# A change to a kernel

A Trainium2 kernel in raw Bass. Each change is traced through the code before it is run; then its result is given, and at the end why.

## The inputs

From the reference program:

~~~python
kernel_name = 'mk_macaron_d1_jaxref_r4_932f1e'
_drawn_inputs = setup_inputs
def setup_inputs(seed: int=0):
    np.random.seed(seed)
    _w = jnp.asarray
    def _L0_attn_setup():
        import jax, jax.numpy as jnp
        from jax import lax
        import numpy as np
        INPUT_DIM, STATE_DIM, CONV_K, EXPAND = (256, 16, 4, 2)
        INNER = INPUT_DIM * EXPAND
        BATCH, SEQ = (2, 512)
        key = jax.random.key(seed)
        ks = jax.random.split(key, 6)
        x = jax.random.normal(ks[0], (BATCH, SEQ, INPUT_DIM), jnp.float32)
        W_in = jax.random.normal(ks[1], (2 * INNER, INPUT_DIM), jnp.float32) * 0.02
        conv_w = jax.random.normal(ks[2], (INNER, 1, CONV_K), jnp.float32) * 0.1
        conv_b = jnp.zeros((INNER,), jnp.float32)
        A_log = jax.random.normal(ks[3], (INNER, STATE_DIM), jnp.float32)
        D = jnp.ones((INNER,), jnp.float32)
        W_out = jax.random.normal(ks[4], (INPUT_DIM, INNER), jnp.float32) * 0.02
        return {'x': x, 'W_in': W_in, 'conv_w': conv_w, 'conv_b': conv_b, 'A_log': A_log, 'D': D, 'W_out': W_out}
    _L0_attn_in = _L0_attn_setup()
    def _L0_ffn_setup():
        import jax, jax.numpy as jnp
        import numpy as np
        SINKHORN_ITERS = 8
        TEMPERATURE = 1.0
        EPS = 1e-06
        def sinkhorn(t):
            t = jnp.log(jnp.clip(t, EPS)) / TEMPERATURE
            for _ in range(SINKHORN_ITERS):
                t = t - jax.nn.logsumexp(t, axis=-2, keepdims=True)
                t = t - jax.nn.logsumexp(t, axis=-1, keepdims=True)
            return jnp.exp(t)
        key = jax.random.key(seed)
        k1, k2, k3 = jax.random.split(key, 3)
        B, N, D, E = (4, 1024, 256, 8)
        x = jax.random.normal(k1, (B, N, D), dtype=jnp.float32)
        gate_w = jax.random.normal(k2, (D, E), dtype=jnp.float32) * D ** (-0.5)
        experts = jax.random.normal(k3, (E, D, D), dtype=jnp.float32) * D ** (-0.5)
        return {'x': x, 'gate_w': gate_w, 'experts': experts}
    _L0_ffn_in = _L0_ffn_setup()
    _d = {'L0_attn_x': _L0_attn_in['x'], 'L0_attn_W_in': _L0_attn_in['W_in'], 'L0_attn_conv_w': _L0_attn_in['conv_w'], 'L0_attn_conv_b': _L0_attn_in['conv_b'], 'L0_attn_A_log': _L0_attn_in['A_log'], 'L0_attn_D': _L0_attn_in['D'], 'L0_attn_W_out': _L0_attn_in['W_out'], 'L0_ffn_gate_w': _L0_ffn_in['gate_w'], 'L0_ffn_experts': _L0_ffn_in['experts']}
    _x0 = _d['L0_attn_x']
    _d['L0_attn_x'] = jax.random.normal(jax.random.fold_in(jax.random.key(seed), 1), (8, 2048, 256), dtype=_x0.dtype)
    del _x0
    return _d
def setup_inputs(seed=0):
    import zlib
    import numpy as np
    out = dict(_drawn_inputs(seed))
    spreads = {'L0_attn_conv_b': (0.0, 0.1), 'L0_attn_D': (1.0, 0.592)}
    factors = {'L0_attn_A_log': 7.58}
    for name, (base, spread) in spreads.items():
        noise = np.random.default_rng([zlib.crc32(name.encode()), seed]).standard_normal(out[name].shape)
        drawn = base * np.exp(spread * noise) if base else spread * noise
        out[name] = jnp.asarray(drawn.astype(out[name].dtype))
    for name, factor in factors.items():
        out[name] = (out[name] * factor).astype(out[name].dtype)
    return out
~~~

## The kernel

This version passes the check below. Parts that the changes do not touch are left out, as marked.

~~~python
from contextlib import ExitStack
import numpy as np
import concourse.bass as bass
from concourse import mybir
ALU = mybir.AluOpType
ACT = mybir.ActivationFunctionType
F32 = mybir.dt.float32
BF16 = mybir.dt.bfloat16
I32 = mybir.dt.int32
U32 = mybir.dt.uint32
AX = mybir.AxisListType
P = 128
NB = 8
NT = 2048
D = 256
KD = D // P
T = NT // P
E = 8
M = NT // E
NH = M // P
SL = E * NH
R = NB * E
YR = E * (M + 1)
# ... lines 24 to 28 left out
CH = 512
# ... lines 30 to 34 left out
def count(value):
    return max(value, 0) if isinstance(value, int) else value
def constants(nc, g, w, ctx):
    def sb(name, shape, dt=F32):
        return ctx.enter_context(nc.sbuf_tensor(name, shape, dt))
    g.ident = sb("ident", [P, P])
# ... lines 41 to 53 left out
    g.slot_gate = sb("slot_gate", [P, NB, SL])
    g.token_row = sb("token_row", [P, NB, T], I32)
    g.passed_dve, g.passed_pool, g.passed_sp = (
        ctx.enter_context(nc.semaphore(n)) for n in ("passed_dve", "passed_pool", "passed_sp"))
    with ExitStack() as c2:
# ... lines 59 to 66 left out
        def _(pool):
# ... lines 68 to 82 left out
        def _(sp):
# ... lines 84 to 96 left out
        def _(act):
# ... lines 98 to 102 left out
def route(nc, g, x, tag):
    x_in = x.rearrange("b (p t) d -> b p t d", t=T)
    xn_out = g.normed.rearrange("(b p t) d -> b p t d", p=P, t=T)
    with ExitStack() as ctx:
        def sb(name, shape, dt=F32):
            return ctx.enter_context(nc.sbuf_tensor(f"{name}_{tag}", shape, dt))
        def sem(name):
            return nc.alloc_semaphore(f"{name}_{tag}")
# ... lines 111 to 120 left out
def logits_stage(nc, g, x_in, xn_out, probs, tag, ctx):
    def sb(name, shape, dt=F32):
        return ctx.enter_context(nc.sbuf_tensor(f"{name}_{tag}", shape, dt))
    def sem(name):
        return nc.alloc_semaphore(f"{name}_{tag}")
# ... lines 126 to 128 left out
    WHEN, LAG = 3, 2
# ... lines 130 to 136 left out
    turned = [sb(f"turned{i}", [P, 2, KD, P]) for i in range(NB4)]
    ps_turn = [ctx.enter_context(nc.psum_tensor(f"ps_turn{i}_{tag}", [P, CH], F32)) for i in range(NB4)]
    ps_logit = [ctx.enter_context(nc.psum_tensor(f"ps_logit{u}_{tag}", [P, CH], F32)) for u in range(2)]
# ... lines 140 to 146 left out
        sem(n) for n in ("eps_set", "stats_done", "moments_done", "std_done", "rstd_done", "shift_done"))
    normed, turns_done, logits_done, probs_done = (
        sem(n) for n in ("normed", "turns_done", "logits_done", "probs_done"))
# ... lines 150 to 152 left out
    def _(sp):
# ... lines 154 to 159 left out
        def load_over(b, u, turn):
            sp.wait_ge(row_out[u], turn * 16)
            sp.sem_inc(g.passed_sp, 1)
# ... lines 163 to 177 left out
    def _(dve):
        def copy(b, i):
            dve.wait_ge(turns_done, b * G2 + i + 1)
            dve.wait_ge(logits_done, count(b * G2 + i - NB4 + 1))
            nc.vector.tensor_copy(turned[i % NB4][:].rearrange("p t k n -> p (t k n)"),
                                  ps_turn[i % NB4][:]).then_inc(turned_copied[0], 1)
# ... lines 184 to 189 left out
        def turn(it):
            for u in range(U):
                b, i = it * U + u, u % 2
                first = isinstance(b, int) and b == 0
                for t in range(T):
                    if t == 0:
                        dve.wait_ge(row_in[u], (it + 1) * 16)
                    nc.vector.bn_stats(stats[i][:, t, :], rows_[u][:, t, :]).then_inc(stats_done, 1)
                    if not first and t % 4 == WHEN:
                        copy(b - 1, t // 4 * 2)
                dve.wait_ge(stats_done, (b + 1) * T)
                dve.sem_inc(g.passed_dve, 1)
                for t in range(T):
                    nc.vector.bn_aggr(moments[i][:, t, :], stats[i][:, t, :]).then_inc(moments_done, 1)
                dve.wait_ge(std_done, b + 1)
                nc.vector.reciprocal(rstd[i][:], std[i][:]).then_inc(rstd_done, 1)
                dve.wait_ge(rstd_done, b + 1)
                nc.vector.scalar_tensor_tensor(shift[i][:], moments[i][:, :, 0], -1.0, rstd[i][:],
                                               ALU.mult, ALU.mult).then_inc(shift_done, 1)
                if not first:
                    clip(b - 1, 1 - i)
# ... lines 211 to 216 left out
    def _(act):
        def copy(b, i):
            act.wait_ge(turns_done, b * G2 + i + 1)
            act.wait_ge(logits_done, count(b * G2 + i - NB4 + 1))
            nc.scalar.copy(turned[i % NB4][:].rearrange("p t k n -> p (t k n)"),
                           ps_turn[i % NB4][:]).then_inc(turned_copied[1], 1)
        def turn(it):
            for u in range(U):
                b, i = it * U + u, u % 2
                act.wait_ge(moments_done, (b + 1) * T)
                nc.scalar.activation(std[i][:], moments[i][:, :, 1], ACT.Sqrt, bias=eps[:, 0:1]
                                     ).then_inc(std_done, 1)
                act.wait_ge(shift_done, b + 1)
                for t in range(T):
                    nc.scalar.activation(rows_[u][:, t, :], rows_[u][:, t, :], ACT.Identity,
                                         bias=shift[i][:, t:t + 1], scale=rstd[i][:, t:t + 1]
                                         ).then_inc(normed, 1)
                    if t % 4 == 2 and t > 4:
                        copy(b, t // 4 * 2 - 1)
                copy(b, G2 - 1)
# ... lines 237 to 239 left out
    def _(pe):
        def transpose(b, u, i):
            pe.wait_ge(normed, b * T + 2 * i + 2)
            pe.wait_ge(turned_copied[i % 2], count(b * (G2 // 2) + i // 2 - NB4 // 2 + 1))
            for t in (2 * i, 2 * i + 1):
                for k in range(KD):
                    c = (t % 2) * KD + k
                    mm = nc.tensor.transpose(ps_turn[i % NB4][:, c * P:(c + 1) * P],
                                             rows_[u][:, t, k * P:(k + 1) * P], g.ident[:])
            mm.then_inc(turns_done, 1)
        def logit(b, u, i):
            pe.wait_ge(turned_copied[i % 2], b * (G2 // 2) + i // 2 + 1)
            if i == 0:
                pe.wait_ge(probs_done, count(b - 1))
            for t in (2 * i, 2 * i + 1):
                for k in range(KD):
                    mm = nc.tensor.matmul(ps_logit[u % 2][:, t * E:(t + 1) * E], turned[i % NB4][:, t % 2, k, :],
                                          g.gate_w[:, k, :], start=(k == 0), stop=(k == KD - 1))
            mm.then_inc(logits_done, 1)
        def turn(it):
            for u in range(U):
                b = it * U + u
                for i in range(G2 + LAG):
                    if i < G2:
                        transpose(b, u, i)
                    if i >= LAG:
                        logit(b, u, i - LAG)
        turns(pe, turn)
def sinkhorn_stage(nc, g, probs, tag, outer, ctx):
    def sb(name, shape, dt=F32, c=ctx):
        return c.enter_context(nc.sbuf_tensor(f"{name}_{tag}", shape, dt))
    def sem(name):
        return nc.alloc_semaphore(f"{name}_{tag}")
# ... lines 273 to 280 left out
    scaled = sb("scaled", [P, T * NB, E])
    weighted = sb("weighted", [P, T, R])
    ps_sum = ctx.enter_context(nc.psum_tensor(f"ps_sum_{tag}", [P, CH], F32))
    ps_rows = [ctx.enter_context(nc.psum_tensor(f"ps_rows{i}_{tag}", [P, CH], F32)) for i in range(4)]
    weighted_done, sums_done, c_done, scaled_done, token_sums_done, r_done, gates_done, turned, copied, half_moved = (
        sem(n) for n in ("weighted", "expert_sums", "expert_scale", "scaled", "token_sums", "token_scale",
# ... lines 287 to 290 left out
    def _(dve):
        nc.vector.memset(r[:], 1.0).then_inc(r_done, 1)
        for i in range(ITERS):
# ... lines 294 to 308 left out
            nc.vector.tensor_reduce(token_sum[:], scaled[:], AX.X, ALU.add).then_inc(token_sums_done, 1)
# ... lines 310 to 315 left out
        for i in range(4):
            dve.wait_ge(turned, 4 * (i + 1))
            for h, half in ((1, second), (0, rows)):
                nc.vector.tensor_copy(half[0:R, :].rearrange("r (p t) -> r t p", t=T)[:, 4 * i:4 * i + 4, :],
                                      ps_rows[i][0:R, :].rearrange("r (t p) -> r t p", p=P)[:, :, h * HP:(h + 1) * HP]
                                      ).then_inc(copied, 1)
    @block.sync
    def _(sp):
        sp.wait_ge(copied, 8)
# ... lines 325 to 327 left out
    def _(pe):
# ... lines 329 to 334 left out
        for t in range(T):
            nc.tensor.transpose(ps_rows[t // 4][0:R, (t % 4) * P:(t % 4 + 1) * P], weighted[:, t, :],
                                g.ident[:]).then_inc(turned, 1)
    return rows
def top_stage(nc, g, rows, tag, ctx):
    def sb(name, shape, dt=F32):
        return ctx.enter_context(nc.sbuf_tensor(f"{name}_{tag}", shape, dt))
    def sem(name):
        return nc.alloc_semaphore(f"{name}_{tag}")
# ... lines 344 to 351 left out
    merged_i = [sb(f"merged_i{i}", [R, M]) for i in range(2)]
    above, equal, swap, gap = (sb(n, [R, M]) for n in ("above", "equal", "swap", "gap"))
    half_turned, half_copied, mirrored, merge_step = (
        sem(n) for n in ("half_turned", "half_copied", "mirrored", "merge_step"))
# ... lines 356 to 370 left out
        sem(n) for n in ("maxed", "indexed", "replaced", "idx_converted", "slots_turned",
                         "tokens_copied", "index_step", "gates_copied2"))
    part_built, part_used, merged = sem("part_built"), sem("part_used"), sem("merged")
    ps_mirror = ctx.enter_context(nc.psum_tensor(f"ps_mirror_{tag}", [P, 2 * M], F32))
    FINAL = (M.bit_length() - 1) % 2
    block = ctx.enter_context(nc.Block())
    @block.gpsimd
    def _(pool):
# ... lines 379 to 383 left out
    def _(dve):
        for k in range(M // 8):
# ... lines 386 to 391 left out
            if k + 1 < M // 8:
                dve.wait_ge(indexed, k + 1)
                nc.vector.match_replace(rows[:], vals[:, s], rows[:], -1.0).then_inc(replaced, 1)
        dve.wait_ge(indexed, M // 8)
# ... lines 396 to 406 left out
        def exchange(xv, xi, yv, yi, high, low, shape):
# ... lines 408 to 415 left out
            merge(nc.vector.tensor_tensor(sw, sw, ab, ALU.add))
            merge(nc.vector.tensor_tensor(gp, gp, sw, ALU.mult))
            steps = [nc.vector.tensor_tensor(high[1], xi, gp, ALU.add)]
# ... lines 419 to 422 left out
        merge(nc.vector.tensor_scalar(merged_i[1][:], ps_mirror[0:R, M:2 * M], float(NT // 2), None, ALU.add))
        dve.wait_ge(idx_conv, 1)
        exchange(vals[0:R, :], idx_f[0:R, :], ps_mirror[0:R, 0:M], merged_i[1][:],
                 (merged_v[0][:], merged_i[0][:]), None, lambda buf: buf[:])
        now, d = 0, M // 2
# ... lines 428 to 435 left out
        dve.sem_inc(merged, 1)
# ... lines 437 to 451 left out
        nc.vector.tensor_tensor(g.slot_token[:], token_f[:].rearrange("p (b e) h -> p b (e h)", b=NB),
                                g.token_base[:].unsqueeze(2).to_broadcast([P, NB, SL]), ALU.add)
# ... lines 454 to 467 left out
        step(nc.vector.scalar_tensor_tensor(key[:], ranks, float(E),
                                            g.expert_of[:].unsqueeze(2).to_broadcast([P, R, T]),
                                            ALU.mult, ALU.add))
        step(nc.vector.scalar_tensor_tensor(key[:], ranks, 0.0, key[:], ALU.is_gt, ALU.mult))
        step(nc.vector.tensor_reduce(won[:], key[:].rearrange("p (b e) t -> p b t e", e=E), AX.X, ALU.max))
        nc.vector.tensor_copy(g.token_row[:], won[:])
    @block.scalar
    def _(act):
        act.wait_ge(moved, 2)
        nc.scalar.mul(g.slot_gate[:].rearrange("p b (e h) -> p (b e) h", h=NH),
                      ps_v[:, 0:R * NH].rearrange("p (h r) -> p r h", h=NH), 0.5).then_inc(gate_copied, 1)
    @block.tensor
    def _(pe):
        pe.wait_ge(mirror_made, 2)
        pe.wait_ge(idx_conv, 1)
        for q, src in enumerate((vals, idx_f)):
            for h in range(NH):
                nc.tensor.transpose(ps_half[:, (q * NH + h) * P:(q * NH + h + 1) * P], src[:, h * P:(h + 1) * P], g.ident[:]).then_inc(half_turned, 1)
        for q in range(2):
            for h in range(NH):
                pe.wait_ge(half_copied, q * NH + h + 1)
                first = q * M + (NH - 1 - h) * P
                mm = nc.tensor.matmul(ps_mirror[0:R, first:first + P], half_t[q][h][:, R:P], mirror[:],
                                      start=True, stop=True)
        mm.then_inc(mirrored, 1)
        pe.wait_ge(merged, 1)
        for src, dst in ((merged_i[FINAL], ps_t), (merged_v[FINAL], ps_v)):
            for h in range(NH):
                mm = nc.tensor.transpose(dst[:, h * R:(h + 1) * R], src[:, h * P:(h + 1) * P],
                                         g.ident[0:R, 0:R])
            mm.then_inc(moved, 1)
# ... lines 499 to 503 left out
def mixer(nc, g, x, ctx):
    def sb(name, shape, dt=F32):
        return ctx.enter_context(nc.sbuf_tensor(name, shape, dt))
    def sem(name):
        return ctx.enter_context(nc.semaphore(name))
    def ps(name):
        return ctx.enter_context(nc.psum_tensor(name, [P, CH], F32))
    NS, NX, NY, NK, NRES = 6, 3, 2, 4, 4
# ... lines 512 to 514 left out
    ADD = BACK + NK
    SCALES = ADD + T + 1
    TURN = SCALES + 5
# ... lines 518 to 526 left out
    x1 = sb("x1", [P, T, D])
    x1t = sb("x1t", [P, KD, NT])
    resid = [sb(f"resid{i}", [P, 2, D]) for i in range(NRES)]
    picked = [sb(f"picked{i}", [P, D]) for i in range(NX)]
    picked_t = [sb(f"picked_t{i}", [P, KD, P]) for i in range(2)]
    routed = [sb(f"routed{i}", [P, D]) for i in range(NY)]
    back = [sb(f"back{i}", [P, D]) for i in range(NK)]
    expert = [sb(f"expert{i}", [P, KD, D]) for i in range(2)]
    slot_now = sb("slot_now", [P, SL], I32)
    gate_now = sb("gate_now", [P, SL])
    row_now = sb("row_now", [P, T], I32)
# ... lines 538 to 554 left out
        sem(n) for n in ("res_done", "res_copied", "res_gated", "xc_done", "soft_step", "soft_done", "drive_done"))
# ... lines 556 to 558 left out
    picked_in = [sem(f"picked_in{i}") for i in range(NX)]
    pick_turned, pick_copied, expert_done, routed_scaled = (
        sem(n) for n in ("pick_turned", "pick_copied", "expert_done", "routed_scaled"))
    expert_in = [sem(f"expert_in{i}") for i in range(2)]
    routed_out = [sem(f"routed_out{i}") for i in range(NY)]
    back_in = [sem(f"back_in{i}") for i in range(NK)]
    x_in, x1_added = sem("m_x_in"), sem("x1_added")
    x1_stored = [sem(f"x1_stored{i}") for i in range(2)]
    stats_done, moments_done, log_done, rstd_done, shift_done, normed, x1_turned, x1t_copied = (
        sem(n) for n in ("m_stats_done", "m_moments_done", "m_log_var_done", "m_rstd_done", "m_shift_done",
                         "m_normed", "x1_turned", "x1t_copied"))
# ... lines 570 to 574 left out
    routed_v = g.routed[0].rearrange("(m e) d -> e m d", e=E)
# ... lines 576 to 580 left out
    def projections(b, q, last):
# ... lines 582 to 588 left out
        first = TURN + 4
        if not last and first <= q < first + 3 * C:
            branch, unit = (("ssm", 0), ("res", 0), ("ssm", 1))[(q - first) // C]
            return branch, b + 1, unit, (q - first) % C
# ... lines 593 to 610 left out
    def _(sp):
        def load_expert(nb, e):
            sp.wait_ge(expert_done, count(nb * SL + (e - 2) * NH + NH if e >= 2 else nb * SL))
            sp.dma_start(expert[e % 2][:], g.experts[e].rearrange("(k p) f -> p k f", p=P)
                         ).then_inc(expert_in[e % 2], 16)
        def load_x(nb):
            sp.dma_start(x1[:], x_v[bass.ds(nb, 1)].rearrange("a p t d -> p (a t) d")).then_inc(x_in, 16)
        def store_slots(nb, s):
            e, h = s // NH, s % NH
            sp.wait_ge(routed_scaled, nb * SL + s + 1)
            sp.dma_start(routed_v[e, 1 + h * P:1 + (h + 1) * P, :],
                         routed[s % NY][:]).then_inc(routed_out[s % NY], 16)
            if h == NH - 1 and e + 2 < E:
                load_expert(nb, e + 2)
        def store_x1(nb):
            for i in range(2):
                sp.wait_ge(x1_added, nb * T + (i + 1) * TH)
                sp.dma_start(x1_v[bass.ds(nb, 1), :, i * TH:(i + 1) * TH, :].rearrange("a p t d -> p (a t) d"),
                             x1[:, i * TH:(i + 1) * TH, :]).then_inc(x1_stored[i], 16)
        def load_resid(b, r):
            sp.dma_start(resid[r % NRES][:], x1_v[bass.ds(b, 1), :, 2 * r:2 * r + 2, :].rearrange("a p t d -> p (a t) d")
                         ).then_inc(resid_in[r % NRES], 16)
        def load_resids(b):
            for i in range(2):
                sp.wait_ge(x1_stored[i], (b + 1) * 16)
                sp.sem_inc(g.passed_sp, 1)
# ... lines 637 to 639 left out
        def store_result(b, r):
            sp.wait_ge(out_added, b * G2 + r + 1)
            sp.dma_start(x2_v[bass.ds(b, 1), :, 2 * r:2 * r + 2, :].rearrange("a p t d -> p (a t) d"), resid[r % NRES][:]
# ... lines 643 to 646 left out
        def body(b, first, last):
            if not last:
                for i in range(NK):
                    sp.wait_ge(back_in[i], (b + 1) * 16 * (T // NK))
                    sp.sem_inc(g.passed_sp, 1)
                load_expert(b + 1, 0)
                load_expert(b + 1, 1)
            for s in range(SL):
                if not first and s % 2:
# ... lines 656 to 658 left out
                if s == SL - 1:
                    sp.wait_ge(x1_turned, (b + 1) * G2)
                    sp.sem_inc(g.passed_sp, 1)
                    sp.wait_ge(y_done, b * J + 1)
                    sp.sem_inc(g.passed_sp, 1)
                    sp.wait_ge(out_done, count(b * G2))
                    sp.sem_inc(g.passed_sp, 1)
# ... lines 666 to 683 left out
    def _(pool):
        def pick(nb, s):
            if s == 0:
                pool.wait_ge(now_set, (nb + 1) * 3)
            pool.wait_ge(pick_turned, nb * SL + (s - NX + 1 if s >= NX else 0))
            pool.sem_inc(g.passed_pool, 1)
            nc.gpsimd.indirect_dma_start(
                out=picked[s % NX][:], out_offset=None, in_=g.normed,
                in_offset=bass.IndirectOffsetOnAxis(ap=slot_now[:, s:s + 1].bitcast(U32), axis=0)
            ).then_inc(picked_in[s % NX], 16)
        def bring_back(nb, t):
            if t == 0:
                for i in range(NY):
                    pool.wait_ge(routed_out[i], (nb + 1) * 16 * (SL // NY))
            pool.wait_ge(x1_added, nb * T + (t - NK + 1 if t >= NK else 0))
            pool.sem_inc(g.passed_pool, 1)
            nc.gpsimd.indirect_dma_start(
                out=back[t % NK][:], out_offset=None, in_=g.routed[0],
                in_offset=bass.IndirectOffsetOnAxis(ap=row_now[:, t:t + 1].bitcast(U32), axis=0)
            ).then_inc(back_in[t % NK], 16)
        def add_step(b, j):
            pool.wait_ge(soft_done, b * J + j + 1)
            pool.sem_inc(g.passed_pool, 1)
            nc.gpsimd.dma_start(out=delta[j % 2][:], in_=xc_now[j], accum_op=ALU.add).then_inc(step_added[j % 2], 16)
        def body(b, first, last):
            if not last:
                for s in range(NX):
                    pick(b + 1, s)
            for q in range(1, J * N, 2):
                pool.wait_ge(state_ready, b * J * N + q + 1)
                pool.sem_inc(g.passed_pool, 1)
                nc.gpsimd.dma_start(out=state[q % NS][:], in_=state[q % NS - 1][:], accum_op=ALU.add
# ... lines 716 to 721 left out
                for v in (q, q + 1):
                    if NX <= v - 1 < SL:
# ... lines 724 to 733 left out
    def _(dve):
        def set_now(nb):
            for i in range(NK):
                dve.wait_ge(back_in[i], nb * 16 * (T // NK))
            nc.vector.tensor_copy(slot_now[:], g.slot_token[:, bass.ds(nb, 1), :].rearrange("p a s -> p (a s)")).then_inc(now_set, 1)
            dve.wait_ge(routed_scaled, nb * SL)
            nc.vector.tensor_copy(gate_now[:], g.slot_gate[:, bass.ds(nb, 1), :].rearrange("p a s -> p (a s)")).then_inc(now_set, 1)
            nc.vector.tensor_copy(row_now[:], g.token_row[:, bass.ds(nb, 1), :].rearrange("p a s -> p (a s)")).then_inc(now_set, 1)
        def add_routed(nb, t):
            if t == 0:
                dve.wait_ge(x_in, (nb + 1) * 16)
            dve.wait_ge(back_in[t % NK], (nb * (T // NK) + t // NK + 1) * 16)
            nc.vector.tensor_tensor(x1[:, t, :], x1[:, t, :], back[t % NK][:], ALU.add).then_inc(x1_added, 1)
            dve.wait_ge(x1_added, nb * T + t + 1)
            nc.vector.bn_stats(stats[:, t, :], x1[:, t, :]).then_inc(stats_done, 1)
        def aggregate(nb):
            dve.wait_ge(stats_done, (nb + 1) * T)
            dve.sem_inc(g.passed_dve, 1)
# ... lines 752 to 758 left out
        def normalise(nb, t):
# ... lines 760 to 763 left out
            nc.vector.tensor_scalar(x1[:, t, :], x1[:, t, :], rstd[:, t:t + 1], shift[:, t:t + 1],
                                    ALU.mult, ALU.add).then_inc(normed, 1)
        def conv(b, j, taps):
            u = b * J + j
            v = delta[j % 2]
            for i in taps:
# ... lines 770 to 773 left out
                else:
                    dve.wait_ge(conv_step, u * (KC - 1) + i)
                    ins = nc.vector.scalar_tensor_tensor(v[:], conv_in[:, k:k + NT], g.conv_w[:, j, k:k + 1], v[:],
                                                         ALU.mult, ALU.add)
# ... lines 778 to 785 left out
        def combine(b, j):
# ... lines 787 to 790 left out
            nc.vector.scalar_tensor_tensor(y_now[j], res[j % 2][:], g.skip[:, j:j + 1], xc_now[j], ALU.add, ALU.mult
                                           ).then_inc(y_done, 1)
        def add_out(b, r, last):
            dve.wait_ge(out_done, b * G2 + r + 1)
            dve.wait_ge(resid_in[r % NRES], (b * (G2 // NRES) + r // NRES + 1) * 16)
            nc.vector.tensor_tensor(resid[r % NRES][:].rearrange("p t d -> p (t d)"), out_bank(r, last)[:],
                                    resid[r % NRES][:].rearrange("p t d -> p (t d)"), ALU.add).then_inc(out_added, 1)
# ... lines 798 to 803 left out
        def body(b, first, last):
            if not last:
                set_now(b + 1)
            for j in range(J):
                for n in range(N):
# ... lines 809 to 812 left out
                    nc.vector.tensor_tensor_scan(state[q % NS][:], state[q % NS][:], drive[j % 2][:], 0.0,
                                                 ALU.mult, ALU.add).then_inc(state_ready, 1)
                    if not first:
# ... lines 816 to 850 left out
    def _(act):
        def read_bank(nb, s):
            act.wait_ge(pick_turned, nb * SL + min(s + 1, SL))
            act.wait_ge(expert_done, nb * SL + s)
            if s < SL:
                nc.scalar.copy(picked_t[s % 2][:].rearrange("p k n -> p (k n)"), ps_rows[0][:, 0:KD * P]
# ... lines 857 to 859 left out
            if s:
                act.wait_ge(routed_out[(s - 1) % NY], (nb * (SL // NY) + (s - 1) // NY) * 16)
                nc.scalar.activation(routed[(s - 1) % NY][:], ps_rows[0][:, CH - D:CH], ACT.Identity,
                                     scale=gate_now[:, s - 1:s]).then_inc(routed_scaled, 1)
        def deviation(nb):
            act.wait_ge(moments_done, (nb + 1) * T)
            act.wait_ge(normed, nb * T)
            nc.scalar.activation(rstd[:], moments[:, :, 1], ACT.Ln, bias=eps[:, 0:1]).then_inc(log_done, 1)
            act.wait_ge(log_done, nb + 1)
            nc.scalar.activation(rstd[:], rstd[:], ACT.Exp, scale=-0.5).then_inc(rstd_done, 1)
        def copy_turned(nb, i):
            act.wait_ge(x1_turned, nb * G2 + i + 1)
            nc.scalar.copy(x1t[:].rearrange("p k (n t) -> p t k n", t=T)[:, 2 * i:2 * i + 2],
                           ps_rows[i % 2][:].rearrange("p (t k n) -> p t k n", t=2, k=KD)).then_inc(x1t_copied, 1)
# ... lines 874 to 879 left out
        def copy_res(b, j, c):
            u = b * J + j
            act.wait_ge(res_done, u * C + c + 1)
            if c == 0:
                act.wait_ge(y_done, count(u - 1))
# ... lines 885 to 901 left out
        def soft_exp(b, j):
            u = b * J + j
            act.wait_ge(xc_done, u + 1)
            nc.scalar.activation(delta[j % 2][:], xc_now[j], ACT.Exp, scale=-1.0).then_inc(soft_step, 1)
# ... lines 906 to 909 left out
        def square(b, j):
            u = b * J + j
            act.wait_ge(xc_done, u + 1)
            act.wait_ge(state_ready, count((u - 1) * N))
# ... lines 914 to 916 left out
        def body(b, first, last):
            for j in range(J):
                for n in range(N):
# ... lines 920 to 923 left out
                    if q % 2:
                        act.wait_ge(pair_used, count(b * (J * N // 2) + before // 2 + 1))
                    elif before >= 0:
                        act.wait_ge(*pair_landed(b, before // 2))
                    elif not first:
                        act.wait_ge(*pair_landed(b - 1, (before + J * N) // 2))
                    nc.scalar.activation(state[q % NS][:], delta[j % 2][:], ACT.Exp, scale=g.neg_a[:, j, n:n + 1]
# ... lines 931 to 955 left out
        for s in range(SL + 1):
            if s < SL:
                act.wait_ge(pick_turned, s + 1)
                act.wait_ge(expert_done, count(s - 1))
                nc.scalar.copy(picked_t[s % 2][:].rearrange("p k n -> p (k n)"), ps_sum[s % 2][:, 0:KD * P]
                               ).then_inc(pick_copied, 1)
            if s:
                act.wait_ge(expert_done, s)
                act.wait_ge(now_set, 3)
                act.wait_ge(routed_out[(s - 1) % NY], (s - 1) // NY * 16)
                nc.scalar.activation(routed[(s - 1) % NY][:], ps_sum[2 + (s - 1) % 2][:, 0:D], ACT.Identity,
                                     scale=gate_now[:, s - 1:s]).then_inc(routed_scaled, 1)
# ... lines 968 to 985 left out
    def _(pe):
        def fill_bank(nb, s):
# ... lines 988 to 992 left out
            if s:
                e = (s - 1) // NH
                pe.wait_ge(expert_in[e % 2], (nb * (E // 2) + e // 2 + 1) * 16)
                for k in range(KD):
                    mm = nc.tensor.matmul(ps_rows[0][:, CH - D:CH], picked_t[(s - 1) % 2][:, k, :], expert[e % 2][:, k, :],
                                          start=(k == 0), stop=(k == KD - 1))
                mm.then_inc(expert_done, 1)
            if s < SL:
                full = [len([v for v in range(SL) if v % NX == i]) for i in range(NX)]
                pe.wait_ge(picked_in[s % NX], (nb * full[s % NX] + s // NX + 1) * 16)
                for k in range(KD):
                    mm = nc.tensor.transpose(ps_rows[0][:, k * P:(k + 1) * P], picked[s % NX][:, k * P:(k + 1) * P], g.ident[:])
                mm.then_inc(pick_turned, 1)
        def turn_x1(nb, i):
            pe.wait_ge(normed, nb * T + 2 * i + 2)
            if i >= 2:
                pe.wait_ge(x1t_copied, count(nb * G2 + i - 1))
            elif i == 0:
                pe.wait_ge(routed_scaled, (nb + 1) * SL)
            else:
                pe.wait_ge(out_added, count((nb - 1) * G2))
            for t in (2 * i, 2 * i + 1):
                for k in range(KD):
                    c = (t % 2) * KD + k
                    mm = nc.tensor.transpose(ps_rows[i % 2][:, c * P:(c + 1) * P], x1[:, t, k * P:(k + 1) * P], g.ident[:])
            mm.then_inc(x1_turned, 1)
        def project(bank, col, c):
            for k in range(KD):
                mm = nc.tensor.matmul(ps_proj[bank][:], g.w_in[:, k, col:col + P], x1t[:, k, c * CH:(c + 1) * CH],
                                      start=(k == 0), stop=(k == KD - 1))
            return mm
        def project_ssm(b, j, c):
# ... lines 1025 to 1027 left out
            if c >= 2:
                pe.wait_ge(ssm_copied, count(u * C + c - 1))
            elif j == 2:
                pe.wait_ge(ssm_copied, u * C)
            else:
                pe.wait_ge(res_copied, count((u, u, None, u - 1)[j] * C))
            project(c % 2, j * P, c).then_inc(ssm_done, 1)
        def project_res(b, j, c):
            u = b * J + j
            if c >= 2:
                pe.wait_ge(res_copied, count(u * C + c - 1))
# ... lines 1039 to 1043 left out
        def project_out(b, r, last):
# ... lines 1045 to 1049 left out
            for t in (2 * r, 2 * r + 1):
                for j in range(J):
                    mm = nc.tensor.matmul(out_bank(r, last)[:, (t % 2) * D:(t % 2 + 1) * D],
                                          y_now[j].rearrange("p (n t) -> p n t", t=T)[:, :, t],
                                          g.w_out[:, j, :], start=(j == 0), stop=(j == J - 1))
            mm.then_inc(out_done, 1)
        def beside(b, v, last):
            j, n = v // N, v % N
            if not last and FFN <= v <= FFN + SL:
                fill_bank(b + 1, v - FFN)
            chunk = projections(b, v, last)
            if chunk:
                (project_ssm if chunk[0] == "ssm" else project_res)(*chunk[1:])
            if not last and TURN <= v < TURN + 4:
                for i in range(2 * (v - TURN), 2 * (v - TURN) + 2):
                    turn_x1(b + 1, i)
        def body(b, first, last):
            for v in range(LEAD):
                beside(b, v, last)
            for j in range(J):
                for n in range(1, N, 2):
                    q = j * N + n
                    for c in range(C):
                        if c == 0:
                            pe.wait_ge(*pair_landed(b, q // 2))
                        if n == 1:
                            pe.wait_ge(gated, count((b * J + j - 1) * C + c + 1))
                        mm = nc.tensor.matmul(ps_sum[c][:], g.ident[:], state[q % NS][:, c * CH:(c + 1) * CH],
                                              start=(n == 1), stop=(n == N - 1))
                    mm.then_inc(pair_used, 1)
                    if q + LEAD - 1 < J * N:
                        beside(b, q + LEAD - 1, last)
                    if not first and q < T:
                        project_out(b - 1, q // 2, False)
                    if q + LEAD < J * N:
                        beside(b, q + LEAD, last)
        for s in range(SL + 1):
            if s < SL:
                pe.wait_ge(picked_in[s % NX], (s // NX + 1) * 16)
                pe.wait_ge(pick_copied, count(s - 1))
                for k in range(KD):
                    mm = nc.tensor.transpose(ps_sum[s % 2][:, k * P:(k + 1) * P], picked[s % NX][:, k * P:(k + 1) * P], g.ident[:])
                mm.then_inc(pick_turned, 1)
            if s:
                e = (s - 1) // NH
                pe.wait_ge(pick_copied, s)
                pe.wait_ge(routed_scaled, count(s - 2))
                pe.wait_ge(expert_in[e % 2], (e // 2 + 1) * 16)
                for k in range(KD):
                    mm = nc.tensor.matmul(ps_sum[2 + (s - 1) % 2][:, 0:D], picked_t[(s - 1) % 2][:, k, :], expert[e % 2][:, k, :],
                                          start=(k == 0), stop=(k == KD - 1))
                mm.then_inc(expert_done, 1)
        for i in range(G2):
            turn_x1(0, i)
        for c in range(C):
            project_ssm(0, 0, c)
        for c in range(C):
            project_res(0, 0, c)
        for c in range(C):
            project_ssm(0, 1, c)
        batches(pe, body)
        for r in range(G2):
            project_out(NB - 1, r, True)
def ffn(nc, g, x, out, ctx):
    def sb(name, shape, dt=F32):
        return ctx.enter_context(nc.sbuf_tensor(name, shape, dt))
    def sem(name):
# ... lines 1117 to 1132 stand in the diff
    expert_in, now_set, rows_set = sem("f_expert_in"), sem("f_now_set"), sem("f_rows_set")
    picked_in = [sem(f"f_picked_in{i}") for i in range(NX)]
    routed_out = [sem(f"f_routed_out{i}") for i in range(NY)]
# ... lines 1136 to 1143 stand in the diff
    block = ctx.enter_context(nc.Block())
    def rounds(eng, turn):
        turn(0, 0)
        turn(0, 1)
        with eng.Fori(1, NB // 2 - 1) as i:
            turn(i, 0)
            turn(i, 1)
        for i in range(NB // 2 - 1, NB // 2 + 1):
            turn(i, 0)
# ... lines 1153 to 1179 stand in the diff
                sp.wait_ge(out_stored[odd], i * 16)
                load_x(b, odd)
        for e in range(E):
            sp.dma_start(expert[:, e, :, :], g.experts[e].rearrange("(k p) f -> p k f", p=P)).then_inc(expert_in, 16)
        load_x(0, 0)
        load_x(1, 1)
        rounds(sp, turn)
        for odd in range(2):
            sp.wait_ge(out_stored[odd], NB // 2 * 16)
    @block.gpsimd
# ... lines 1190 to 1217 stand in the diff
        def set_slots(b, odd):
            for k in range(NX):
                dve.wait_ge(picked_in[k], count((b - 1) * 16 * (SL // NX)))
            nc.vector.tensor_copy(slot_now[odd][:], g.slot_token[:, bass.ds(b, 1), :].rearrange("p a s -> p (a s)")
                                  ).then_inc(now_set, 1)
        def set_rows(b, odd):
            for k in range(NK):
                dve.wait_ge(back_in[k], count((b - 1) * 16 * (T // NK)))
            nc.vector.tensor_copy(row_now[odd][:], g.token_row[:, bass.ds(b, 1), :].rearrange("p a s -> p (a s)")
# ... lines 1227 to 1285 stand in the diff
def program(nc, w, g):
    with ExitStack() as ctx:
        constants(nc, g, w, ctx)
        route(nc, g, w.x, "in")
        with ExitStack() as c1:
            mixer(nc, g, w.x, c1)
        route(nc, g, g.x2, "mid")
        with ExitStack() as c1:
            ffn(nc, g, g.x2, w.out, c1)
def kernel(L0_attn_x, L0_attn_W_in, L0_attn_conv_w, L0_attn_conv_b, L0_attn_A_log, L0_attn_D, L0_attn_W_out,
           L0_ffn_gate_w, L0_ffn_experts):
    import concourse.bacc as bacc
    from concourse.bass_utils import run_bass_kernel_spmd
    nc = bacc.Bacc("TRN2", target_bir_lowering=False, num_devices=1)
    arrays = {}
    def given(name, a):
        a = np.ascontiguousarray(a)
        arrays[name] = a
        return nc.dram_tensor(name, a.shape, mybir.dt.from_np(a.dtype), kind="ExternalInput").ap()
    w, g = Bag(), Bag()
    w.x = given("in_x", L0_attn_x)
    w.A_log = given("in_a_log", L0_attn_A_log)
    w.w_in_t = given("in_w_in_t", L0_attn_W_in.T)
    w.w_out_t = given("in_w_out_t", L0_attn_W_out.T)
    w.conv_w = given("in_conv_w", L0_attn_conv_w.reshape(INNER, KC))
    w.conv_b_t = given("in_conv_b_t", L0_attn_conv_b.reshape(J, P).T)
    w.skip_t = given("in_skip_t", L0_attn_D.reshape(J, P).T)
    w.gate_w = given("in_gate_w", L0_ffn_gate_w)
    g.experts = given("in_experts", L0_ffn_experts)
    w.out = nc.dram_tensor("out", (NB, NT, D), F32, kind="ExternalOutput").ap()
    g.normed = nc.dram_tensor("normed_rows", (NB * NT, D), F32).ap()
    g.routed = [nc.dram_tensor(f"routed_rows{i}", (YR, D), F32).ap() for i in range(2)]
    g.x1 = nc.dram_tensor("x1_rows", (NB * NT, D), F32).ap()
    g.x2 = nc.dram_tensor("x2_rows", (NB, NT, D), F32).ap()
    program(nc, w, g)
    r = run_bass_kernel_spmd(nc, [arrays], core_ids=[0])
    return r.results[0]["out"]
~~~

## The check

Each version is built for the chip and then run in the instruction-level simulator with its race detector on. The run must end, and the outputs must be finite and agree with the reference within bounds. A version can fail by a data race, a semaphore race, a deadlock, NaN or inf, wrong values, a read of memory that it has not written, or a refusal by the build. The simulator fills memory that was never written with NaN and refuses most reads of bytes that still belong to an earlier tile.

## Change 1, to the kernel above

~~~diff
--- before.py
+++ after.py
@@ -1117,16 +1117,15 @@
         return ctx.enter_context(nc.semaphore(name))
     def ps(name):
         return ctx.enter_context(nc.psum_tensor(name, [P, CH], F32))
-    NX = NY = NK = 8
+    NX, NY, NK = 8, 4, 8
     NT4 = 4
-    BRING, JOIN = SL + 6, SL + 10
+    LAG = E + 3
     expert = sb("f_expert", [P, E, KD, D])
     slot_now = [sb(f"f_slot_now{i}", [P, SL], I32) for i in range(2)]
     row_now = [sb(f"f_row_now{i}", [P, T], I32) for i in range(2)]
     picked = [sb(f"f_picked{i}", [P, D]) for i in range(NX)]
-    picked_t = [sb(f"f_picked_t{i}", [P, KD, P]) for i in range(NT4)]
-    routed = [sb(f"f_routed{i}", [P, D]) for i in range(NY)]
-    back = [sb(f"f_back{i}", [P, D]) for i in range(NK)]
+    picked_t = [sb(f"f_picked_t{i}", [P, NH, KD, P]) for i in range(NT4)]
+    routed = [sb(f"f_routed{i}", [P, NH, D]) for i in range(NY)]
     total = [sb(f"f_total{i}", [P, T, D]) for i in range(2)]
     ps_turn = [ps(f"f_ps_turn{i}") for i in range(NT4)]
     ps_out = [ps(f"f_ps_out{i}") for i in range(NT4)]
@@ -1136,8 +1135,7 @@
     back_in = [sem(f"f_back_in{i}") for i in range(NK)]
     x_in = [sem(f"f_x_in{i}") for i in range(2)]
     out_stored = [sem(f"f_out_stored{i}") for i in range(2)]
-    turned, copied, product, scaled, added = (
-        sem(n) for n in ("f_turned", "f_copied", "f_product", "f_scaled", "f_added"))
+    turned, copied, product, scaled = (sem(n) for n in ("f_turned", "f_copied", "f_product", "f_scaled"))
     x_v = x.rearrange("b (p t) d -> b p t d", t=T)
     out_v = out.rearrange("b (p t) d -> b p t d", t=T)
     routed_v = [table.rearrange("(m e) d -> e m d", e=E) for table in g.routed]
@@ -1153,27 +1151,28 @@
             turn(i, 1)
     def there(b):
         return not isinstance(b, int) or 0 <= b < NB
-    def behind(i, odd, s, lag):
-        k = (lag - s + SL - 1) // SL
-        return 2 * i + odd - k, s - lag + SL * k, (odd - k) % 2, i + (odd - k) // 2
+    def behind(i, odd, e):
+        k = (LAG - e + E - 1) // E
+        return 2 * i + odd - k, e - LAG + E * k, (odd - k) % 2, i + (odd - k) // 2
     @block.sync
     def _(sp):
         def load_x(b, odd):
             sp.dma_start(total[odd][:], x_v[bass.ds(b, 1)].rearrange("a p t d -> p (a t) d")).then_inc(x_in[odd], 16)
         def turn(i, odd):
             b = 2 * i + odd
-            for s in range(SL):
-                e, h = s // NH, s % NH
+            for e in range(E):
                 if there(b):
-                    if s == 0:
+                    if e == 0:
                         for k in range(NK):
                             sp.wait_ge(back_in[k], count((b - 1) * 16 * (T // NK)))
                             sp.sem_inc(g.passed_sp, 1)
-                    sp.wait_ge(scaled, b * SL + s + 1)
-                    sp.dma_start(routed_v[odd][e, 1 + h * P:1 + (h + 1) * P, :],
-                                 routed[s % NY][:]).then_inc(routed_out[s % NY], 16)
-                if s == JOIN - SL + 2 and there(b - 2):
-                    sp.wait_ge(added, (b - 1) * T)
+                    sp.wait_ge(scaled, (b * E + e + 1) * NH)
+                    sp.dma_start(routed_v[odd][e, 1:1 + M, :].rearrange("(h p) d -> p h d", p=P),
+                                 routed[e % NY][:]).then_inc(routed_out[e % NY], 16)
+                if e == LAG - E + 2 and there(b - 2):
+                    for k in range(NK):
+                        sp.wait_ge(back_in[k], count((b - 1) * 16 * (T // NK)))
+                        sp.sem_inc(g.passed_sp, 1)
                     sp.dma_start(out_v[bass.ds(b - 2, 1)].rearrange("a p t d -> p (a t) d"), total[odd][:]
                                  ).then_inc(out_stored[odd], 16)
             if there(b) and there(b - 2):
@@ -1190,28 +1189,33 @@
     def _(pool):
         def turn(i, odd):
             b = 2 * i + odd
-            for s in range(SL):
+            for e in range(E):
                 if there(b):
-                    if s == 0:
+                    if e == 0:
                         pool.wait_ge(now_set, b + 1)
-                    pool.wait_ge(turned, count(b * SL + s - NX + 1))
+                    pool.wait_ge(turned, count(b * E + e - NX // NH + 1))
                     pool.sem_inc(g.passed_pool, 1)
-                    nc.gpsimd.indirect_dma_start(
-                        out=picked[s % NX][:], out_offset=None, in_=g.normed,
-                        in_offset=bass.IndirectOffsetOnAxis(ap=slot_now[odd][:, s:s + 1].bitcast(U32), axis=0)
-                    ).then_inc(picked_in[s % NX], 16)
-                m, t, table, _ = behind(i, odd, s, BRING)
+                    for s in range(e * NH, (e + 1) * NH):
+                        nc.gpsimd.indirect_dma_start(
+                            out=picked[s % NX][:], out_offset=None, in_=g.normed,
+                            in_offset=bass.IndirectOffsetOnAxis(ap=slot_now[odd][:, s:s + 1].bitcast(U32), axis=0)
+                        ).then_inc(picked_in[s % NX], 16)
+                m, first, table, turn_of = behind(i, odd, e)
                 if there(m):
-                    if t == 0:
+                    if first == 0:
                         pool.wait_ge(rows_set, m + 1)
+                        pool.sem_inc(g.passed_pool, 1)
                         for k in range(NY):
-                            pool.wait_ge(routed_out[k], (m + 1) * 16 * (SL // NY))
-                    pool.wait_ge(added, count(m * T + t - NK + 1))
-                    pool.sem_inc(g.passed_pool, 1)
-                    nc.gpsimd.indirect_dma_start(
-                        out=back[t % NK][:], out_offset=None, in_=g.routed[table],
-                        in_offset=bass.IndirectOffsetOnAxis(ap=row_now[table][:, t:t + 1].bitcast(U32), axis=0)
-                    ).then_inc(back_in[t % NK], 16)
+                            pool.wait_ge(routed_out[k], (m + 1) * 16 * (E // NY))
+                            pool.sem_inc(g.passed_pool, 1)
+                        pool.wait_ge(x_in[table], (turn_of + 1) * 16)
+                        pool.sem_inc(g.passed_pool, 1)
+                    for t in range(first * (T // E), (first + 1) * (T // E)):
+                        nc.gpsimd.indirect_dma_start(
+                            out=total[table][:, t, :], out_offset=None, in_=g.routed[table],
+                            in_offset=bass.IndirectOffsetOnAxis(ap=row_now[table][:, t:t + 1].bitcast(U32), axis=0),
+                            compute_op=ALU.add
+                        ).then_inc(back_in[t % NK], 16)
         rounds(pool, turn)
     @block.vector
     def _(dve):
@@ -1227,59 +1231,60 @@
                                   ).then_inc(rows_set, 1)
         def turn(i, odd):
             b = 2 * i + odd
-            for s in range(SL):
+            for e in range(E):
                 if there(b):
-                    dve.wait_ge(turned, b * SL + s + 1)
-                    dve.wait_ge(product, count(b * SL + s - NT4 + 1))
-                    nc.vector.tensor_copy(picked_t[s % NT4][:].rearrange("p k n -> p (k n)"),
-                                          ps_turn[s % NT4][:, 0:KD * P]).then_inc(copied, 1)
-                if s == 2 and there(b + 1) and not (isinstance(b, int) and b < 0):
+                    dve.wait_ge(turned, b * E + e + 1)
+                    dve.wait_ge(product, count(b * E + e - NT4 + 1))
+                    nc.vector.tensor_copy(picked_t[e % NT4][:].rearrange("p h k n -> p (h k n)"),
+                                          ps_turn[e % NT4][:]).then_inc(copied, 1)
+                if e == 1 and there(b + 1) and not (isinstance(b, int) and b < 0):
                     set_slots(b + 1, 1 - odd)
-                m, t, table, turn_of = behind(i, odd, s, JOIN)
-                if there(m):
-                    if t == 0:
-                        dve.wait_ge(x_in[table], (turn_of + 1) * 16)
-                    dve.wait_ge(back_in[t % NK], (m * (T // NK) + t // NK + 1) * 16)
-                    nc.vector.tensor_tensor(total[table][:, t, :], total[table][:, t, :], back[t % NK][:], ALU.add
-                                            ).then_inc(added, 1)
-                if s == JOIN - SL and there(b):
+                if e == LAG - E + 1 and there(b):
                     set_rows(b, odd)
         set_slots(0, 0)
         rounds(dve, turn)
     @block.scalar
     def _(act):
         def slots(b):
-            for s in range(SL):
-                act.wait_ge(product, b * SL + s + 1)
-                act.wait_ge(routed_out[s % NY], (b * (SL // NY) + s // NY) * 16)
-                nc.scalar.activation(routed[s % NY][:], ps_out[s % NT4][:, 0:D], ACT.Identity,
-                                     scale=g.slot_gate[:, bass.ds(b, 1), s:s + 1].rearrange("p a s -> p (a s)")).then_inc(scaled, 1)
+            for e in range(E):
+                act.wait_ge(product, b * E + e + 1)
+                act.wait_ge(routed_out[e % NY], (b * (E // NY) + e // NY) * 16)
+                for h in range(NH):
+                    s = e * NH + h
+                    nc.scalar.activation(routed[e % NY][:, h, :], ps_out[e % NT4][:, h * D:(h + 1) * D], ACT.Identity,
+                                         scale=g.slot_gate[:, bass.ds(b, 1), s:s + 1].rearrange("p a s -> p (a s)")
+                                         ).then_inc(scaled, 1)
         slots(0)
         with act.Fori(1, NB) as b:
             slots(b)
     @block.tensor
     def _(pe):
-        def turn(b, s):
-            pe.wait_ge(picked_in[s % NX], (b * (SL // NX) + s // NX + 1) * 16)
-            pe.wait_ge(copied, count(b * SL + s - NT4 + 1))
-            for k in range(KD):
-                mm = nc.tensor.transpose(ps_turn[s % NT4][:, k * P:(k + 1) * P], picked[s % NX][:, k * P:(k + 1) * P], g.ident[:])
+        def turn(b, e):
+            pe.wait_ge(copied, count(b * E + e - NT4 + 1))
+            for h in range(NH):
+                s = e * NH + h
+                pe.wait_ge(picked_in[s % NX], (b * (SL // NX) + s // NX + 1) * 16)
+                for k in range(KD):
+                    c = h * KD + k
+                    mm = nc.tensor.transpose(ps_turn[e % NT4][:, c * P:(c + 1) * P], picked[s % NX][:, k * P:(k + 1) * P],
+                                             g.ident[:])
             mm.then_inc(turned, 1)
-        def apply_expert(b, s):
-            pe.wait_ge(copied, b * SL + s + 1)
-            pe.wait_ge(scaled, count(b * SL + s - NT4 + 1))
-            for k in range(KD):
-                mm = nc.tensor.matmul(ps_out[s % NT4][:, 0:D], picked_t[s % NT4][:, k, :], expert[:, s // NH, k, :],
-                                      start=(k == 0), stop=(k == KD - 1))
+        def apply_expert(b, e):
+            pe.wait_ge(copied, b * E + e + 1)
+            pe.wait_ge(scaled, count((b * E + e - NT4 + 1) * NH))
+            for h in range(NH):
+                for k in range(KD):
+                    mm = nc.tensor.matmul(ps_out[e % NT4][:, h * D:(h + 1) * D], picked_t[e % NT4][:, h, k, :],
+                                          expert[:, e, k, :], start=(k == 0), stop=(k == KD - 1))
             mm.then_inc(product, 1)
         def slots(b):
-            for s in range(SL + 1):
-                if s < SL:
-                    turn(b, s)
-                if s == 1 and isinstance(b, int):
+            for e in range(E + 1):
+                if e < E:
+                    turn(b, e)
+                if e == 1 and isinstance(b, int):
                     pe.wait_ge(expert_in, E * 16)
-                if s:
-                    apply_expert(b, s - 1)
+                if e:
+                    apply_expert(b, e - 1)
         slots(0)
         with pe.Fori(1, NB) as b:
             slots(b)
~~~

### Trace

1. The hunks, in diff order.
   - Sizes: NY goes from 8 to 4; `LAG = 11`; `picked_t` becomes 4 × [P,2,2,128]; `routed` becomes 4 × [P,2,256]; the eight `back` tiles and semaphore `added` are removed.
   - `behind` now works per expert.
   - SP: one store per expert; the result store waits on `back_in` instead of `added`.
   - Pool: two picks per expert; two gathers per expert that accumulate straight into `total`.
   - DVE: copies of a full bank; the join is gone; `set_slots` runs at e=1, `set_rows` at e=4.
   - ACT: two scalings per expert. PE: four transposes per bank and two matmul groups per bank.

2. Sizes and space. NH=2, SL=16, T=16, E=8. `routed` holds 4×2 KiB, as 8×1 KiB did. `picked_t` grows from 4 KiB to 8 KiB per partition. `back` gives up 8 KiB. The total shrinks by 4 KiB, so space is no concern.

3. `behind`: k=(18-e)//8, which is 2 for e=0..2 and 1 for e=3..7. Then `first` = 5,6,7,0,1,2,3,4, and each value covers two t, so all 16 are met once. In turn (0,1), e=3 gives m=0, table 0, turn_of 0. In turn (1,0), e=0 gives m=0, first=5; e=3 gives m=1, table 1, turn_of 0. In turn (4,1), e=2 gives m=7, first=7, the last pair. The mapping is complete.

4. Do the picks overwrite live data? Expert e writes `picked[2e%8]` and the next, after `turned >= b*8+e-3`, so expert e-4 has been transposed. PE waits `picked_in[s%8] >= (2b+s//8+1)*16`; for b=1, s=8 that is 64, the fourth pick on that semaphore. The third pick was waited on by PE before the fourth could be issued. One DMA is in flight per semaphore here.

5. PSUM. Four transposes fill 4×128 columns of one bank, and `pe.wait_ge(copied, b*8+e-3)` frees it. In `ps_out`, h=0 finishes before h=1 issues its start. The Trainium skill's page on PSUM says that start clears bits, not data, so columns 0–255 stay and h=1 overwrites its own columns. Reuse waits `scaled >= (b*8+e-3)*2`, which covers both ACT reads of expert e-4. DVE reuses `picked_t` after `product >= b*8+e-3`. Each bank is handed over by a wait.

6. Routed stores. ACT writes `routed[e%4]` after `routed_out[e%4] >= (2b+e//4)*16`; for b=1, e=0 that is 32, which is the two stores of batch 0 in that slot. SP waits `(b*8+e+1)*2` on `scaled`. The view "(h p) d -> p h d" of rows 1..256 puts slot h*128+p at the same row as before. The next store in a slot follows ACT's wait on the previous one, so this semaphore is ordered too.

7. Could it deadlock? At the head of turn b, SP waits for `back_in` (b-1)*32, i.e. the gathers of batch b-2, issued up to pool turn b, e=2. Pool reaches there with `turned >= 8b-1` and `now_set >= b+1`, set by DVE in turn b-1. Gathers of m=b-1 at e=3 want `rows_set >= b` (DVE turn b-1, e=4), all stores of b-1 and `x_in` for b-1 (end of SP turn b-1). That load follows the store of b-3, whose gathers were issued by pool turn b-1, e=2. No cycle appears; the drain turns 8 and 9 carry waits of 224 and 256, and each `back_in[k]` gets 8×32=256.

8. Is the accumulation legal? It goes from the Pool queue, fp32 into SBUF, which is the software path that accumulation needs. Each destination [P,256] at t is separate from the others. `x_in[table] >= (turn_of+1)*16` precedes the first gather of a batch, so the load of x has landed before the adds. The repeated source rows do no harm. The `compute_op` keyword is not documented in the printed lines.

9. `set_slots(b+1)` waits for `picked_in` b*32. Can a later pick fill that count? Picks of batch b on a semaphore start only after the old slot is turned, and PE waited for its arrival first. Closed by `pe.wait_ge(picked_in...)`.

10. Now the same question for `back_in`. Before the change, every gather waited `added >= m*T+t-7`, and DVE added only after waiting for that slot's gather; each `back_in` had one DMA in flight. That wait is gone. Within a batch, t=0 and t=8 both increment `back_in[0]` by 16 with nothing between. Waits use only multiples of 32, so that pair alone would be a complete sum.

11. Across batches, for `back_in[0]`: m=0 t=0 issues in turn 1, e=3; m=0 t=8 in turn 1, e=7; m=1 t=0 in turn 2, e=3. SP in turn 2 waits for 32, both before storing to table 0 and before storing `total[0]`. Is m=0 t=8 known complete before m=1 t=0 issues? The waits of pool before the latter are `turned >= 16`, `rows_set >= 2`, `routed_out >= 64` for every slot, and `x_in[1] >= 16`.
   - `rows_set` 2 comes from `set_rows(1)`, which waits `back_in >= count(0)` = 0.
   - `routed_out` 64 comes from SP turn 1, whose `back_in` wait is also 0.
   - `x_in[1]` comes from the initial load.
   - `turned` depends on picks, copies and products only.
   None of these contains the completion of batch 0's gathers.

12. In the loop, b=4: SP waits for 96, meaning batches 0..2. Gathers of m=3 are released by `rows_set` 4 and stores of batch 3, which follow waits of 64 only (batches 0..1). So batch 3's t=0 can add to the count while batch 2's t=8 is unfinished. The gap is always one batch.

13. Does queue order close this? Both gathers are on the Pool queue. The skill's DMA page says that two DMAs through one queue are not ordered in completion, that sixteen engines finish independently, and that two in flight sharing a semaphore let the later one's increments fill the earlier one's wait. So `sp.wait_ge(back_in[k], count((b-1)*16*(T // NK)))` can be met by different sets of increments. `set_rows` has the same weak wait. The pool's `sem_inc` lines follow other waits and do not cover `back_in`.

14. Consequences: SP may store `total[odd]`, overwrite the routed table, or DVE may replace `row_now`, with an old gather pending. In simulated time the gap is several experts, so values would probably come out right; the fault is one of order, for the race detector.

15. Weighing. Arithmetic, banks, indices and progress hold. The finding is the removal of `added` without another ordering between batch m's gathers and batch m+1's on one `back_in`. It exists in every pair of batches, and the weak wait is met before the data access behind it. The forecast is a semaphore race; the doubt is whether the detector takes Pool-queue gathers as completing in order.

Verdict before the run: it fails with a semaphore race (chance of passing: 34 in 100).

### Result

The version failed with a semaphore race.

~~~text
SemaphoreRace: Pool (I-11566) increments semaphore 183:f_back_in0 from 32 to 48 and is not ordered after SP (I-10969)'s wait for it >= 32, which can be met by Pool (I-11474) (incremented it to 32) and also by this update: on hardware the wait may pass after either.
~~~

## Trying a fix

Steps 11 and 13 found this: SP (I-10969)'s wait for `f_back_in0` >= 32 counts batch 0's gathers, yet Pool (I-11566), likely batch 1's t=0, raises it 32 to 48 unordered. Pool must first await batch m-1's gathers; doing so in `set_rows` would deadlock.

~~~diff
--- before.py
+++ after.py
@@ -1204,4 +1204,7 @@
                 if there(m):
                     if first == 0:
+                        for k in range(NK):
+                            pool.wait_ge(back_in[k], count(m * 16 * (T // NK)))
+                            pool.sem_inc(g.passed_pool, 1)
                         pool.wait_ge(rows_set, m + 1)
                         pool.sem_inc(g.passed_pool, 1)
~~~

Before batch m's first gather, Pool awaits m*32 on all eight `back_in` semaphores, so each new increment follows every increment that the SP and DVE waits count. The awaited gathers were all issued earlier by Pool itself, through e=2 of the same turn, so no cycle appears. The remaining risks are 64 more increments of `passed_pool` and a second fault in the new accumulation that the first one hid; both look smaller than the closed gap. Chance of passing: 85 in 100.

The patched version passed the check.

The run confirms that the order closes the race; it was not made on a chip. The patch cures the fault: Pool passes batch m-1's total before batch m's first gather. It gives up overlap between consecutive batches' gathers, and later picks in Pool's program wait too. The cause's "would deadlock" is false: batch b-1's last gathers need `turned` >= 8b+7, which PE reaches with the copies `set_rows(b)` follows.

## Why change 1 failed

By the skill's DMA page, DMAs in flight on one semaphore can fill each other's counts. An uncounted increment must be ordered after the wait or after the increments it counted. Before the change, Pool's wait on `added` and DVE's per-gather `back_in` wait gave that order.

On a chip a late gather of batch 0 could be masked by batch 1's early engine increments, so SP could store `total` too soon.

The trace in hindsight. The forecast was right, and by the right cause; steps 11 and 12 decided it, and their counts hold. Step 11 is loose in two places. Its list leaves out `now_set` >= 3, and `turned` does not depend on picks, copies and products only: `apply_expert` waits for `scaled`, and ACT waits for `routed_out` before it scales. Neither chain holds a wait on `back_in` above 0, so the conclusion stands. The failing run settles step 15's doubt: the checker does not take Pool-queue gathers as completing in order. Step 8's doubt about `compute_op` is eased too, since the build accepted it and the patched version, which keeps it, passed.

To carry over. When a change removes the consumer that waited for each DMA, check, for every wait on a semaphore those DMAs increment, that each increment the wait does not count is ordered after the wait or after the increments it counts. If one is ordered after neither, the wait can pass before a counted DMA has landed.
